# A change to a kernel

A Trainium2 kernel in raw Bass. Each change is traced through the code before it is run; then its result is given, and at the end why.

## The inputs

From the reference program:

~~~python
kernel_name = 'mk_dlrm_tower_d1_rec_r8_7f6306'
~~~

The reference program's inputs, by name, type and shape:

~~~text
r_dense_features: float32 [512, 128]
ids: int32 [512, 26]
tbl_0: float32 [125000, 128]
tbl_1: float32 [1000, 128]
tbl_2: float32 [12500, 128]
tbl_3: float32 [12500, 128]
tbl_4: float32 [12500, 128]
tbl_5: float32 [1250, 128]
tbl_6: float32 [1000, 128]
tbl_7: float32 [12500, 128]
tbl_8: float32 [12500, 128]
tbl_9: float32 [1250, 128]
tbl_10: float32 [12500, 128]
tbl_11: float32 [12500, 128]
tbl_12: float32 [1250, 128]
tbl_13: float32 [12500, 128]
tbl_14: float32 [1000, 128]
tbl_15: float32 [1250, 128]
tbl_16: float32 [1250, 128]
tbl_17: float32 [1250, 128]
tbl_18: float32 [1000, 128]
tbl_19: float32 [1000, 128]
tbl_20: float32 [1000, 128]
tbl_21: float32 [1000, 128]
tbl_22: float32 [1000, 128]
tbl_23: float32 [1250, 128]
tbl_24: float32 [1250, 128]
tbl_25: float32 [1250, 128]
W_top1: float32 [607, 512]
b_top1: float32 [512]
W_top2: float32 [512, 256]
b_top2: float32 [256]
W_top3: float32 [256, 1]
~~~

## The kernel

This version passes the check below.

~~~python
from contextlib import ExitStack
import concourse.bass as bass
from concourse import mybir
F32 = mybir.dt.float32
I32 = mybir.dt.int32
U32 = mybir.dt.uint32
F32R = mybir.dt.float32r
ALU = mybir.AluOpType
ACT = mybir.ActivationFunctionType
P = 128
B = 512
D = 128
F = 26
N = F + 1
TILES = B // P
H1, H2 = 512, 256
QUAD = 32
QUADS = P // QUAD
BLOCKS = P // QUADS
CHUNKS = 4
FIRST_R, LAST_R = 16, 20
REPEAT = LAST_R - FIRST_R + 1
ROWS = N + REPEAT
UNDER = [(0, 0, 4, 21, ROWS), (1, 0, 4, 16, ROWS), (2, 0, 2, 25, ROWS), (2, 2, 4, 10, ROWS), (3, 0, 4, 12, ROWS)]
OVER = [(0, 0, 4, 0, 21), (1, 0, 4, 4, 21), (2, 0, 2, 8, 21), (2, 2, 4, 21, 10), (3, 0, 4, 23, 10)]
TABLE_ROWS = [125000, 1000, 12500, 12500, 12500, 1250, 1000, 12500, 12500, 1250, 12500, 12500, 1250,
              12500, 1000, 1250, 1250, 1250, 1000, 1000, 1000, 1000, 1000, 1250, 1250, 1250]
LOOKED_UP = 11
TP = 125
SPREAD = 112
by_size = sorted(range(F), key=lambda f: TABLE_ROWS[f])
LOOKUPS = by_size[:LOOKED_UP]
GATHERED = by_size[LOOKED_UP:]
SLOT_TABLE = [None] + GATHERED + LOOKUPS
TURNED = 1 + len(GATHERED)
NBLK = [TABLE_ROWS[f] // TP for f in LOOKUPS]
MAX_BLOCKS = max(NBLK)
SIZES = sorted(set(NBLK))
RAW = 3
PARTS = 2
HOT = 16
BY_SCALAR = 2
PER_COMPARE = 4
SUMS = 4
FIRST_HOT = [sum(NBLK[:j]) for j in range(LOOKED_UP)]
BY_VECTOR = [n - BY_SCALAR for n in NBLK]
assert all(TABLE_ROWS[f] % TP == 0 for f in LOOKUPS)
PER_GROUP = 4
GROUPS = [list(range(a, a + PER_GROUP)) for a in range(0, TURNED, PER_GROUP)]
assert TURNED == FIRST_R
NG = len(GROUPS)
TURNS = [(t, g) for t in range(TILES) for g in range(NG)]
QUARTERS = H1 // P
HALVES = 2
HALF = BLOCKS // HALVES
PAIRS = P // 2
KEEP = 2
IDS_PARTS = [(0, 1), (1, 4), (4, LOOKED_UP)]
WEIGHTS_AFTER = 6
LOOK_TURNS = [(step, n) for n in range(LOOKED_UP) for step in ("look", "turn")]
TENSOR_STEPS = LOOK_TURNS + [
    ("products", 0), ("turn", 11), ("products", 1), ("turn", 12), ("layer1", 0), ("turn", 13), ("products", 2),
    ("layer2", 0), ("layer1", 1), ("turn", 14), ("layer3", 0), ("layer2", 1), ("turn", 15), ("products", 3),
    ("layer3", 1), ("layer1", 2), ("layer2", 2), ("layer1", 3), ("layer3", 2), ("layer2", 3), ("layer3", 3),
]
VECTOR_STEPS = [
    ("weights", 0), ("products", 0), ("turn", 11), ("products", 1), ("turn", 12), ("turn", 13), ("products", 2),
    ("turn", 14), ("layer3", 0), ("turn", 15), ("products", 3), ("layer3", 1), ("layer3", 2), ("layer3", 3),
]
SCALAR_STEPS = [
    ("products", 0), ("products", 1), ("layer1", 0), ("products", 2), ("layer2", 0), ("layer1", 1), ("layer2", 1),
    ("products", 3), ("layer1", 2), ("layer2", 2), ("layer1", 3), ("layer2", 3),
]
def product_rows():
    held = {}
    for k, c0, c1, m, rows in UNDER + OVER:
        for c in range(c0, c1):
            for n in range(rows):
                held[c, QUAD * k + n] = (n if n < N else n - N + FIRST_R, m + c - c0)
    where, seen = {}, set()
    for at, (n, m) in sorted(held.items()):
        if n != m and (min(n, m), max(n, m)) not in seen:
            seen.add((min(n, m), max(n, m)))
            where[at] = (n, m)
    assert len(seen) == N * (N - 1) // 2
    return where
def dlrm_tower(nc, dense, idx_rows, ids_look, tables, w1, w2, small, out):
    with ExitStack() as ctx:
        def sb(name, shape, dt=F32):
            return ctx.enter_context(nc.sbuf_tensor(name, shape, dt))
        def psum(name, shape):
            return ctx.enter_context(nc.psum_tensor(name, shape, F32))
        def sem(name):
            return ctx.enter_context(nc.semaphore(name))
        idx = sb("idx", [P, TILES, F], I32)
        dense_rows = sb("dense_rows", [P, TILES, D])
        vecs = sb("vecs", [P, KEEP, TURNED - 1, D])
        vecs_t = sb("vecs_t", [P, TILES, PAIRS, ROWS, 2])
        dense_t = sb("dense_t", [P, TILES, P])
        ident = sb("ident", [P, P])
        w1_sb = sb("w1_sb", [P, 2 + CHUNKS, H1])
        w2_sb = sb("w2_sb", [P, H1 // P, H2])
        small_sb = sb("small_sb", [P, 8])
        b1_col, b2_col, w3_col = small_sb[:, 0:4], small_sb[:, 4:6], small_sb[:, 6:8]
        prods = sb("prods", [P, 2, CHUNKS, P])
        h1 = sb("h1", [P, 2, H1 // P, P])
        h2 = sb("h2", [P, 2, H2 // P, P])
        ids_all = sb("ids_all", [P, LOOKED_UP, B], I32)
        row_of = sb("row_of", [P, len(SIZES), MAX_BLOCKS])
        table = sb("table", [P, RAW, MAX_BLOCKS, D])
        table_hi = sb("table_hi", [P, PARTS, MAX_BLOCKS, D], F32R)
        table_lo = sb("table_lo", [P, PARTS, MAX_BLOCKS, D], F32R)
        one_hot = sb("one_hot", [P, HOT, B], F32R)
        distance = sb("distance", [P, BY_SCALAR, B])
        one = sb("one", [P, 1])
        warm = sb("warm", [P, 1])
        y_sb = distance[0:1, 0, :]
        turned = [psum(f"turned{i}", [P, PER_GROUP, P]) for i in range(2)]
        gram = [psum(f"gram{i}", [P, HALVES, 512]) for i in range(2)]
        gram_cols = [g[:, :, 0:N * HALF].rearrange("p h (m b) -> p h m b", b=HALF) for g in gram]
        looked_up = [g[:, h, :] for h in range(HALVES) for g in gram]
        h1_ps = psum("h1_ps", [P, H1 // P, P])
        h2_ps = psum("h2_ps", [P, H1 // P, P])
        rows_ps = h2_ps[:, 2, 0:len(SIZES) * MAX_BLOCKS].rearrange("p (i c) -> p i c", c=MAX_BLOCKS)
        idx_in = sem("idx_in")
        dense_in = sem("dense_in")
        w_in = sem("w_in")
        ids_in = [sem(f"ids_in{i}") for i in range(len(IDS_PARTS))]
        table_in = [sem(f"table_in{i}") for i in range(RAW)]
        rows_ok = sem("rows_ok")
        hi_ok = sem("hi_ok")
        lo_ok = sem("lo_ok")
        rows_ps_ok = sem("rows_ps_ok")
        one_ok = sem("one_ok")
        hot_dve = sem("hot_dve")
        hot_act = sem("hot_act")
        distance_ok = sem("distance_ok")
        hot_used = sem("hot_used")
        look_out = sem("look_out")
        gathered = [[sem(f"gathered{t}_{g}") for g in range(NG)] for t in range(TILES)]
        ident_zero = sem("ident_zero")
        ident_ok = sem("ident_ok")
        w_dense_ok = sem("w_dense_ok")
        turned_ok = sem("turned_ok")
        slots_act = sem("slots_act")
        slots_dve = sem("slots_dve")
        gram_ok = sem("gram_ok")
        prods_dve = sem("prods_dve")
        prods_act = sem("prods_act")
        h1_ok = sem("h1_ok")
        h1_out = sem("h1_out")
        h2_ok = sem("h2_ok")
        h2_out = sem("h2_out")
        y_ok = sem("y_ok")
        y_out = sem("y_out")
        stored = sem("stored")
        BY_ENGINE = (QUADS // 2) * (len(UNDER) + len(OVER))
        def looked(j):
            return FIRST_HOT[j] + NBLK[j]
        def outs(first, n):
            return sum(2 if i % NG == 0 else 1 for i in range(first, n + 1))
        def turn_is_out(engine, n):
            if n < LOOKED_UP:
                engine.wait_ge(slots_act, outs(0, n))
            else:
                engine.wait_ge(slots_dve, outs(LOOKED_UP, n))
        def load_table(engine, j):
            f = LOOKUPS[j]
            rows = tables[f].rearrange("(p c) d -> p c d", p=TP)
            if j >= RAW:
                engine.wait_ge(lo_ok, j - RAW + 1)
            for a, b in [(0, SPREAD), (SPREAD, TP)]:
                engine.dma_start(table[a:b, j % RAW, 0:NBLK[j], :], rows[a:b]).then_inc(table_in[j % RAW], 16)
        def copy_slots(engine, copy, done, n):
            t, g = TURNS[n]
            engine.wait_ge(turned_ok, n + 1)
            slots = GROUPS[g]
            src = turned[n % 2][:].rearrange("d s (r x) -> d s r x", x=2)
            if g == 0:
                copy(dense_t[:, t, :], turned[n % 2][:, 0, :]).then_inc(done, 1)
            copy(vecs_t[:, t, :, slots[0]:slots[-1] + 1, :].rearrange("d r s x -> d s r x"),
                 src[:, 0:len(slots)]).then_inc(done, 1)
        def copy_products(engine, copy, done, t, quads):
            engine.wait_ge(gram_ok, t + 1)
            if t >= 2:
                engine.wait_ge(h1_ok, t - 1)
            def move(q, k, c0, c1, m, rows):
                src = gram_cols[t % 2][QUAD * q:QUAD * q + rows, :, m:m + c1 - c0, :]
                dst = prods[QUAD * k:QUAD * k + rows, t % 2, c0:c1, QUAD * q:QUAD * (q + 1)]
                return copy(dst.rearrange("p c (h b) -> p c h b", h=HALVES), src.rearrange("p h c b -> p c h b"))
            for q in quads:
                for part in UNDER:
                    move(q, *part).then_inc(done, 1)
            for i, q in enumerate(quads):
                for n, part in enumerate(OVER):
                    engine.wait_ge(done, BY_ENGINE * t + len(UNDER) * i + n + 1)
                    move(q, *part).then_inc(done, 1)
        block = ctx.enter_context(nc.Block())
        @block.sync
        def _(sp):
            def load_ids(i):
                a, b = IDS_PARTS[i]
                sp.dma_start(ids_all[:, a:b, :].rearrange("p j b -> p (j b)"),
                             ids_look[0:1, a * B:b * B].to_broadcast([P, (b - a) * B])).then_inc(ids_in[i], 16)
            sp.dma_start(idx[:], idx_rows).then_inc(idx_in, 16)
            load_ids(0)
            sp.dma_start(dense_rows[:], dense).then_inc(dense_in, 16)
            load_table(sp, 1)
            load_ids(1)
            load_table(sp, 2)
            load_ids(2)
            for j in range(3, LOOKED_UP):
                load_table(sp, j)
                if j == WEIGHTS_AFTER:
                    sp.dma_start(w1_sb[:], w1).then_inc(w_in, 16)
                    sp.dma_start(w2_sb[:], w2).then_inc(w_in, 16)
                    sp.dma_start(small_sb[:], small).then_inc(w_in, 16)
            sp.wait_ge(y_out, TILES)
            sp.dma_start(out.rearrange("b o -> o b"), y_sb).then_inc(stored, 16)
            sp.wait_ge(stored, 16)
        @block.gpsimd
        def _(pool):
            def gather(t, g):
                if t >= KEEP:
                    pool.wait_ge(turned_ok, NG * (t - KEEP) + g + 1)
                for s in GROUPS[g]:
                    if s:
                        f = SLOT_TABLE[s]
                        nc.gpsimd.indirect_dma_start(
                            out=vecs[:, t % KEEP, s - 1, :], out_offset=None, in_=tables[f],
                            in_offset=bass.IndirectOffsetOnAxis(
                                ap=idx[:, t, f:f + 1].bitcast(U32), axis=0),
                        ).then_inc(gathered[t][g], 16)
            for i, nb in enumerate(SIZES):
                nc.gpsimd.iota(row_of[:, i, 0:nb], pattern=[[1, nb]], base=0, channel_multiplier=nb,
                               allow_small_or_imprecise_dtypes=True).then_inc(rows_ok, 1)
            nc.gpsimd.memset(ident[:], 0.0).then_inc(ident_zero, 1)
            pool.wait_ge(ident_zero, 1)
            nc.gpsimd.affine_select(out=ident[:], in_=ident[:], compare_op=ALU.not_equal, fill=1.0, base=0,
                                    pattern=[[-1, P]], channel_multiplier=1).then_inc(ident_ok, 1)
            pool.wait_ge(idx_in, 16)
            for t, g in TURNS:
                gather(t, g)
        @block.tensor
        def _(pe):
            def mlp1(t):
                pe.wait_ge(prods_dve, BY_ENGINE * (t + 1))
                pe.wait_ge(prods_act, BY_ENGINE * (t + 1))
                if t == 0:
                    pe.wait_ge(w_in, 48)
                    pe.wait_ge(w_dense_ok, 1)
                if t >= 1:
                    pe.wait_ge(h1_out, QUARTERS * t)
                for o in range(QUARTERS):
                    cols = slice(o * P, (o + 1) * P)
                    nc.tensor.matmul(h1_ps[:, o, :], w1_sb[:, 0, cols], dense_t[:, t, :], start=True, stop=False)
                    for c in range(CHUNKS):
                        mm = nc.tensor.matmul(h1_ps[:, o, :], w1_sb[:, 2 + c, cols], prods[:, t % 2, c, :],
                                              start=False, stop=(c == CHUNKS - 1))
                mm.then_inc(h1_ok, 1)
            def mlp2(t):
                pe.wait_ge(h1_out, QUARTERS * (t + 1))
                if t >= 1:
                    pe.wait_ge(y_out, t)
                for o in range(H2 // P):
                    for c in range(H1 // P):
                        mm = nc.tensor.matmul(h2_ps[:, o, :], w2_sb[:, c, o * P:(o + 1) * P], h1[:, t % 2, c, :],
                                              start=(c == 0), stop=(c == H1 // P - 1))
                mm.then_inc(h2_ok, 1)
            def mlp3(t):
                pe.wait_ge(h2_out, 2 * (t + 1))
                for c in range(H2 // P):
                    mm = nc.tensor.matmul(h2_ps[0:1, 3, :], w3_col[:, c:c + 1], h2[:, t % 2, c, :],
                                          start=(c == 0), stop=(c == H2 // P - 1))
                mm.then_inc(y_ok, 1)
            def turn(n):
                t, g = TURNS[n]
                slots = GROUPS[g]
                if n == 0:
                    pe.wait_ge(ident_ok, 1)
                    pe.wait_ge(dense_in, 16)
                pe.wait_ge(gathered[t][g], 16 * sum(s > 0 for s in slots))
                if n >= 2:
                    turn_is_out(pe, n - 2)
                for i, s in enumerate(slots):
                    mm = nc.tensor.transpose(turned[n % 2][:, i, :],
                                             vecs[:, t % KEEP, s - 1, :] if s else dense_rows[:, t, :], ident[:])
                mm.then_inc(turned_ok, 1)
            def look_up(j):
                if j >= SUMS:
                    pe.wait_ge(look_out, j - SUMS + 1)
                pe.wait_ge(hi_ok, j + 1)
                for c in range(NBLK[j]):
                    k = FIRST_HOT[j] + c
                    if c < BY_VECTOR[j]:
                        pe.wait_ge(hot_dve, sum(BY_VECTOR[:j]) + c + 1)
                    else:
                        pe.wait_ge(hot_act, BY_SCALAR * j + c - BY_VECTOR[j] + 1)
                    nc.tensor.matmul(looked_up[j % SUMS], table_hi[0:TP, j % PARTS, c, :], one_hot[0:TP, k % HOT, :],
                                     start=(c == 0), stop=False)
                pe.wait_ge(lo_ok, j + 1)
                for c in range(NBLK[j]):
                    k = FIRST_HOT[j] + c
                    nc.tensor.matmul(looked_up[j % SUMS], table_lo[0:TP, j % PARTS, c, :], one_hot[0:TP, k % HOT, :],
                                     start=False, stop=(c == NBLK[j] - 1)).then_inc(hot_used, 1)
            def products(t):
                turn_is_out(pe, min(NG * (t + 1), LOOKED_UP) - 1)
                turn_is_out(pe, NG * (t + 1) - 1)
                if t == 0:
                    pe.wait_ge(look_out, LOOKED_UP)
                if t >= 2:
                    pe.wait_ge(prods_dve, BY_ENGINE * (t - 1))
                    pe.wait_ge(prods_act, BY_ENGINE * (t - 1))
                for blk in range(BLOCKS):
                    for q in range(QUADS):
                        r = QUAD * q + blk
                        x = vecs_t[:, t, r // 2, :, r % 2]
                        mm = nc.tensor.matmul(
                            gram_cols[t % 2][QUAD * q:QUAD * q + ROWS, blk // HALF, :, blk % HALF],
                            x[:, 0:ROWS], x[:, 0:N], start=True, stop=True)
                mm.then_inc(gram_ok, 1)
            for step, i in TENSOR_STEPS:
                if step == "turn":
                    turn(i)
                elif step == "look":
                    look_up(i)
                elif step == "products":
                    products(i)
                elif step == "layer1":
                    mlp1(i)
                elif step == "layer2":
                    mlp2(i)
                else:
                    mlp3(i)
        @block.vector
        def _(dve):
            def copy_y(t):
                dve.wait_ge(y_ok, t + 1)
                nc.vector.tensor_copy(y_sb[:, t * P:(t + 1) * P], h2_ps[0:1, 3, :]).then_inc(y_out, 1)
            def make_one_hot(j):
                for i, (a, b) in enumerate(IDS_PARTS):
                    if j == a:
                        dve.wait_ge(ids_in[i], 16)
                c = 0
                while c < BY_VECTOR[j]:
                    k = FIRST_HOT[j] + c
                    n = min(PER_COMPARE, BY_VECTOR[j] - c, HOT - k % HOT)
                    if k + n > HOT:
                        dve.wait_ge(hot_used, k + n - HOT)
                    nc.vector.tensor_tensor(
                        one_hot[0:TP, k % HOT:k % HOT + n, :], ids_all[0:TP, j:j + 1, :].to_broadcast([TP, n, B]),
                        rows_ps[0:TP, SIZES.index(NBLK[j]), c:c + n].unsqueeze(2).to_broadcast([TP, n, B]),
                        ALU.is_equal).then_inc(hot_dve, n)
                    c += n
            def split_table(j):
                dve.wait_ge(hi_ok, j + 1)
                if j >= PARTS:
                    dve.wait_ge(hot_used, looked(j - PARTS))
                nc.vector.tensor_tensor(table_lo[0:TP, j % PARTS, 0:NBLK[j], :], table[0:TP, j % RAW, 0:NBLK[j], :],
                                        table_hi[0:TP, j % PARTS, 0:NBLK[j], :].bitcast(F32),
                                        ALU.subtract).then_inc(lo_ok, 1)
            nc.vector.memset(one[:], 1.0).then_inc(one_ok, 1)
            dve.wait_ge(rows_ok, len(SIZES))
            for i, nb in enumerate(SIZES):
                nc.vector.tensor_copy(rows_ps[0:TP, i, 0:nb], row_of[0:TP, i, 0:nb]).then_inc(rows_ps_ok, 1)
            dve.wait_ge(rows_ps_ok, len(SIZES))
            for j in range(LOOKED_UP):
                make_one_hot(j)
                split_table(j)
            for step, i in VECTOR_STEPS:
                if step == "turn":
                    copy_slots(dve, nc.vector.tensor_copy, slots_dve, i)
                elif step == "products":
                    copy_products(dve, nc.vector.tensor_copy, prods_dve, i, [0, 1])
                elif step == "weights":
                    dve.wait_ge(w_in, 48)
                    nc.vector.tensor_tensor(w1_sb[:, 0, :], w1_sb[:, 0, :], w1_sb[:, 1, :], ALU.add)\
                        .then_inc(w_dense_ok, 1)
                else:
                    copy_y(i)
        @block.scalar
        def _(act):
            def relu1(t):
                if t == 0:
                    act.wait_ge(w_in, 48)
                if t >= 2:
                    act.wait_ge(h2_ok, t - 1)
                act.wait_ge(h1_ok, t + 1)
                for o in range(H1 // P):
                    nc.scalar.activation(h1[:, t % 2, o, :], h1_ps[:, o, :], ACT.Relu,
                                         bias=b1_col[:, o:o + 1]).then_inc(h1_out, 1)
            def relu2(t):
                if t >= 2:
                    act.wait_ge(y_ok, t - 1)
                act.wait_ge(h2_ok, t + 1)
                for o in range(H2 // P):
                    nc.scalar.activation(h2[:, t % 2, o, :], h2_ps[:, o, :], ACT.Relu,
                                         bias=b2_col[:, o:o + 1]).then_inc(h2_out, 1)
            def table_hi_part(j):
                act.wait_ge(table_in[j % RAW], 32 * (j // RAW + 1))
                if j >= PARTS:
                    act.wait_ge(hot_used, looked(j - PARTS))
                nc.scalar.copy(table_hi[0:TP, j % PARTS, 0:NBLK[j], :], table[0:TP, j % RAW, 0:NBLK[j], :])\
                    .then_inc(hi_ok, 1)
            def slots_of_lookup(j):
                act.wait_ge(hot_used, looked(j))
                s = TURNED + j
                again = s + N - FIRST_R if s <= LAST_R else s
                slots = vecs_t[:, :, :, s:again + 1:N - FIRST_R, :].rearrange("p t r s x -> p s (t r) x")
                sums = looked_up[j % SUMS].rearrange("p (s r x) -> p s r x", s=1, x=2)
                nc.scalar.copy(slots, sums.to_broadcast(slots.shape)).then_inc(look_out, 1)
            def make_one_hot_blocks(j):
                if j == 0:
                    act.wait_ge(rows_ok, len(SIZES))
                for i, (a, b) in enumerate(IDS_PARTS):
                    if j == a:
                        act.wait_ge(ids_in[i], 16)
                for i in range(BY_SCALAR):
                    c = BY_VECTOR[j] + i
                    if j:
                        act.wait_ge(hot_act, BY_SCALAR * (j - 1) + i + 1)
                    at = row_of[0:TP, SIZES.index(NBLK[j]), c:c + 1]
                    nc.scalar.activation(distance[0:TP, i, :], ids_all[0:TP, j, :], ACT.Square, bias=at,
                                         scale=-1.0).then_inc(distance_ok, 1)
                for i in range(BY_SCALAR):
                    k = FIRST_HOT[j] + BY_VECTOR[j] + i
                    act.wait_ge(distance_ok, BY_SCALAR * j + i + 1)
                    if k >= HOT:
                        act.wait_ge(hot_used, k - HOT + 1)
                    nc.scalar.activation(one_hot[0:TP, k % HOT, :], distance[0:TP, i, :], ACT.Relu, bias=one[0:TP],
                                         scale=-1.0).then_inc(hot_act, 1)
            act.wait_ge(one_ok, 1)
            nc.scalar.activation(warm[:], one[:], ACT.Relu)
            load_table(act, 0)
            make_one_hot_blocks(0)
            for j in range(PARTS):
                table_hi_part(j)
            make_one_hot_blocks(1)
            for j in range(LOOKED_UP):
                slots_of_lookup(j)
                if j + PARTS < LOOKED_UP:
                    table_hi_part(j + PARTS)
                    make_one_hot_blocks(j + PARTS)
                copy_slots(act, nc.scalar.copy, slots_act, j)
            for step, t in SCALAR_STEPS:
                if step == "products":
                    copy_products(act, nc.scalar.copy, prods_act, t, [2, 3])
                elif step == "layer1":
                    relu1(t)
                else:
                    relu2(t)
def kernel(**inputs):
    import numpy as np
    import concourse.bacc as bacc
    from concourse.bass_utils import run_bass_kernel_spmd
    nc = bacc.Bacc("TRN2", target_bir_lowering=False, num_devices=1)
    arrays = {}
    def given(name, a):
        a = np.ascontiguousarray(a)
        arrays[name] = a
        return nc.dram_tensor(name, a.shape, mybir.dt.from_np(a.dtype), kind="ExternalInput").ap()
    w = np.asarray(inputs["W_top1"])
    w1 = np.zeros((P, 2 + CHUNKS, H1), w.dtype)
    w1[:, 0] = w[0:D]
    w1[:, 1] = w[w.shape[0] - D:]
    number = {}
    for n in range(N):
        for m in range(n + 1, N):
            number[n, m] = len(number)
    feature = [0] + [1 + f for f in SLOT_TABLE[1:]]
    for (c, p), pair in product_rows().items():
        w1[p, 2 + c] = w[D + number[tuple(sorted(feature[s] for s in pair))]]
    w2 = np.asarray(inputs["W_top2"]).reshape(H1 // P, P, H2).transpose(1, 0, 2)
    cols = [np.asarray(inputs[k]).reshape(-1, P).T for k in ("b_top1", "b_top2", "W_top3")]
    ids = np.asarray(inputs["ids"])
    dense = given("dense", np.asarray(inputs["r_dense_features"]).reshape(TILES, P, D).transpose(1, 0, 2))
    idx_rows = given("idx_rows", ids.reshape(TILES, P, F).transpose(1, 0, 2))
    ids_look = given("ids_look", ids.T[LOOKUPS].reshape(1, LOOKED_UP * B))
    tables = [given(f"tbl_{f}", inputs[f"tbl_{f}"]) for f in range(F)]
    w1 = given("w1", w1)
    w2 = given("w2", w2)
    small = given("small", np.concatenate(cols, axis=1))
    out = nc.dram_tensor("y", (B, 1), F32, kind="ExternalOutput").ap()
    dlrm_tower(nc, dense, idx_rows, ids_look, tables, w1, w2, small, out)
    r = run_bass_kernel_spmd(nc, [arrays], core_ids=[0])
    return r.results[0]["y"]
~~~

## The check

Each version is built for the chip and then run in the instruction-level simulator with its race detector on. The run must end, and the outputs must be finite and agree with the reference within bounds. A version can fail by a data race, a semaphore race, a deadlock, NaN or inf, wrong values, a read of memory that it has not written, or a refusal by the build. The simulator fills memory that was never written with NaN and refuses most reads of bytes that still belong to an earlier tile.

## Change 1, to the kernel above

~~~diff
--- before.py
+++ after.py
@@ -51,25 +51,28 @@
 NG = len(GROUPS)
 TURNS = [(t, g) for t in range(TILES) for g in range(NG)]
 QUARTERS = H1 // P
+PER_BANK = QUARTERS // 2
 HALVES = 2
 HALF = BLOCKS // HALVES
 PAIRS = P // 2
 KEEP = 2
 IDS_PARTS = [(0, 1), (1, 4), (4, LOOKED_UP)]
 WEIGHTS_AFTER = 6
+SPREAD_OVER = 6
+LAYER1 = QUARTERS * (1 + CHUNKS)
 LOOK_TURNS = [(step, n) for n in range(LOOKED_UP) for step in ("look", "turn")]
 TENSOR_STEPS = LOOK_TURNS + [
-    ("products", 0), ("turn", 11), ("products", 1), ("turn", 12), ("layer1", 0), ("turn", 13), ("products", 2),
-    ("layer2", 0), ("layer1", 1), ("turn", 14), ("layer3", 0), ("layer2", 1), ("turn", 15), ("products", 3),
-    ("layer3", 1), ("layer1", 2), ("layer2", 2), ("layer1", 3), ("layer3", 2), ("layer2", 3), ("layer3", 3),
+    ("products", 0), ("turn", 11), ("products", 1), ("products and layer1", 2), ("turn", 12), ("turn", 13),
+    ("turn", 14), ("turn", 15), ("products and layer1", 3), ("layer2", 0), ("layer1", 2), ("layer2", 1),
+    ("layer3", 0), ("layer2", 2), ("layer3", 1), ("layer1", 3), ("layer3", 2), ("layer2", 3), ("layer3", 3),
 ]
 VECTOR_STEPS = [
-    ("weights", 0), ("products", 0), ("turn", 11), ("products", 1), ("turn", 12), ("turn", 13), ("products", 2),
-    ("turn", 14), ("layer3", 0), ("turn", 15), ("products", 3), ("layer3", 1), ("layer3", 2), ("layer3", 3),
+    ("weights", 0), ("products", 0), ("turn", 11), ("products", 1), ("turn", 12), ("turn", 13), ("turn", 14),
+    ("turn", 15), ("products", 2), ("products", 3), ("layer3", 0), ("layer3", 1), ("layer3", 2), ("layer3", 3),
 ]
 SCALAR_STEPS = [
-    ("products", 0), ("products", 1), ("layer1", 0), ("products", 2), ("layer2", 0), ("layer1", 1), ("layer2", 1),
-    ("products", 3), ("layer1", 2), ("layer2", 2), ("layer1", 3), ("layer2", 3),
+    ("products", 0), ("products", 1), ("layer1", 0), ("products", 2), ("layer1", 1), ("layer2", 0),
+    ("products", 3), ("layer1", 2), ("layer2", 1), ("layer2", 2), ("layer1", 3), ("layer2", 3),
 ]
 def product_rows():
     held = {}
@@ -119,9 +122,10 @@
         gram = [psum(f"gram{i}", [P, HALVES, 512]) for i in range(2)]
         gram_cols = [g[:, :, 0:N * HALF].rearrange("p h (m b) -> p h m b", b=HALF) for g in gram]
         looked_up = [g[:, h, :] for h in range(HALVES) for g in gram]
-        h1_ps = psum("h1_ps", [P, H1 // P, P])
-        h2_ps = psum("h2_ps", [P, H1 // P, P])
-        rows_ps = h2_ps[:, 2, 0:len(SIZES) * MAX_BLOCKS].rearrange("p (i c) -> p i c", c=MAX_BLOCKS)
+        h1_ps = [psum(f"h1_ps{i}", [P, H1 // P, P]) for i in range(2)]
+        h2_ps = [turned[o][:, 0, :] for o in range(2)]
+        y_ps = gram[0][0:1, 0, 0:P]
+        rows_ps = h1_ps[1][:, 2, 0:len(SIZES) * MAX_BLOCKS].rearrange("p (i c) -> p i c", c=MAX_BLOCKS)
         idx_in = sem("idx_in")
         dense_in = sem("dense_in")
         w_in = sem("w_in")
@@ -183,7 +187,7 @@
         def copy_products(engine, copy, done, t, quads):
             engine.wait_ge(gram_ok, t + 1)
             if t >= 2:
-                engine.wait_ge(h1_ok, t - 1)
+                engine.wait_ge(h1_ok, 2 * (t - 1))
             def move(q, k, c0, c1, m, rows):
                 src = gram_cols[t % 2][QUAD * q:QUAD * q + rows, :, m:m + c1 - c0, :]
                 dst = prods[QUAD * k:QUAD * k + rows, t % 2, c0:c1, QUAD * q:QUAD * (q + 1)]
@@ -243,34 +247,50 @@
                 gather(t, g)
         @block.tensor
         def _(pe):
+            def layer1(t, n):
+                o, c = divmod(n, 1 + CHUNKS)
+                if n == 0:
+                    pe.wait_ge(prods_dve, BY_ENGINE * (t + 1))
+                    pe.wait_ge(prods_act, BY_ENGINE * (t + 1))
+                    if t == 0:
+                        pe.wait_ge(w_in, 48)
+                        pe.wait_ge(w_dense_ok, 1)
+                if n % (LAYER1 // 2) == 0 and t >= 1:
+                    pe.wait_ge(h1_out, QUARTERS * (t - 1) + o + PER_BANK)
+                cols = slice(o * P, (o + 1) * P)
+                to = h1_ps[o // PER_BANK][:, o % PER_BANK, :]
+                if c == 0:
+                    nc.tensor.matmul(to, w1_sb[:, 0, cols], dense_t[:, t, :], start=True, stop=False)
+                elif n % (LAYER1 // 2) < LAYER1 // 2 - 1:
+                    nc.tensor.matmul(to, w1_sb[:, 1 + c, cols], prods[:, t % 2, c - 1, :], start=False,
+                                     stop=(c == CHUNKS))
+                else:
+                    nc.tensor.matmul(to, w1_sb[:, 1 + c, cols], prods[:, t % 2, c - 1, :], start=False,
+                                     stop=True).then_inc(h1_ok, 1)
             def mlp1(t):
-                pe.wait_ge(prods_dve, BY_ENGINE * (t + 1))
-                pe.wait_ge(prods_act, BY_ENGINE * (t + 1))
+                for n in range(LAYER1):
+                    layer1(t, n)
+            def mlp2(t):
+                if t >= 1:
+                    pe.wait_ge(h2_out, 2 * t)
+                for half in range(2):
+                    for o in range(H2 // P):
+                        for c in range(PER_BANK * half, PER_BANK * (half + 1)):
+                            if o == 0:
+                                pe.wait_ge(h1_out, QUARTERS * t + c + 1)
+                            mm = nc.tensor.matmul(h2_ps[o], w2_sb[:, c, o * P:(o + 1) * P], h1[:, t % 2, c, :],
+                                                  start=(c == 0), stop=(c == H1 // P - 1))
+                        if half == 1:
+                            mm.then_inc(h2_ok, 1)
+            def mlp3(t):
                 if t == 0:
-                    pe.wait_ge(w_in, 48)
-                    pe.wait_ge(w_dense_ok, 1)
-                if t >= 1:
-                    pe.wait_ge(h1_out, QUARTERS * t)
-                for o in range(QUARTERS):
-                    cols = slice(o * P, (o + 1) * P)
-                    nc.tensor.matmul(h1_ps[:, o, :], w1_sb[:, 0, cols], dense_t[:, t, :], start=True, stop=False)
-                    for c in range(CHUNKS):
-                        mm = nc.tensor.matmul(h1_ps[:, o, :], w1_sb[:, 2 + c, cols], prods[:, t % 2, c, :],
-                                              start=False, stop=(c == CHUNKS - 1))
-                mm.then_inc(h1_ok, 1)
-            def mlp2(t):
-                pe.wait_ge(h1_out, QUARTERS * (t + 1))
+                    pe.wait_ge(prods_dve, BY_ENGINE * 3)
+                    pe.wait_ge(prods_act, BY_ENGINE * 3)
                 if t >= 1:
                     pe.wait_ge(y_out, t)
-                for o in range(H2 // P):
-                    for c in range(H1 // P):
-                        mm = nc.tensor.matmul(h2_ps[:, o, :], w2_sb[:, c, o * P:(o + 1) * P], h1[:, t % 2, c, :],
-                                              start=(c == 0), stop=(c == H1 // P - 1))
-                mm.then_inc(h2_ok, 1)
-            def mlp3(t):
-                pe.wait_ge(h2_out, 2 * (t + 1))
                 for c in range(H2 // P):
-                    mm = nc.tensor.matmul(h2_ps[0:1, 3, :], w3_col[:, c:c + 1], h2[:, t % 2, c, :],
+                    pe.wait_ge(h2_out, 2 * t + c + 1)
+                    mm = nc.tensor.matmul(y_ps, w3_col[:, c:c + 1], h2[:, t % 2, c, :],
                                           start=(c == 0), stop=(c == H2 // P - 1))
                 mm.then_inc(y_ok, 1)
             def turn(n):
@@ -303,7 +323,7 @@
                     k = FIRST_HOT[j] + c
                     nc.tensor.matmul(looked_up[j % SUMS], table_lo[0:TP, j % PARTS, c, :], one_hot[0:TP, k % HOT, :],
                                      start=False, stop=(c == NBLK[j] - 1)).then_inc(hot_used, 1)
-            def products(t):
+            def products(t, layer1_of=None):
                 turn_is_out(pe, min(NG * (t + 1), LOOKED_UP) - 1)
                 turn_is_out(pe, NG * (t + 1) - 1)
                 if t == 0:
@@ -318,6 +338,9 @@
                         mm = nc.tensor.matmul(
                             gram_cols[t % 2][QUAD * q:QUAD * q + ROWS, blk // HALF, :, blk % HALF],
                             x[:, 0:ROWS], x[:, 0:N], start=True, stop=True)
+                        done = QUADS * blk + q + 1
+                        if layer1_of is not None and done % SPREAD_OVER == 0 and done // SPREAD_OVER <= LAYER1:
+                            layer1(layer1_of, done // SPREAD_OVER - 1)
                 mm.then_inc(gram_ok, 1)
             for step, i in TENSOR_STEPS:
                 if step == "turn":
@@ -326,6 +349,8 @@
                     look_up(i)
                 elif step == "products":
                     products(i)
+                elif step == "products and layer1":
+                    products(i, i - 2)
                 elif step == "layer1":
                     mlp1(i)
                 elif step == "layer2":
@@ -336,7 +361,7 @@
         def _(dve):
             def copy_y(t):
                 dve.wait_ge(y_ok, t + 1)
-                nc.vector.tensor_copy(y_sb[:, t * P:(t + 1) * P], h2_ps[0:1, 3, :]).then_inc(y_out, 1)
+                nc.vector.tensor_copy(y_sb[:, t * P:(t + 1) * P], y_ps).then_inc(y_out, 1)
             def make_one_hot(j):
                 for i, (a, b) in enumerate(IDS_PARTS):
                     if j == a:
@@ -384,17 +409,18 @@
                 if t == 0:
                     act.wait_ge(w_in, 48)
                 if t >= 2:
-                    act.wait_ge(h2_ok, t - 1)
-                act.wait_ge(h1_ok, t + 1)
+                    act.wait_ge(h2_ok, 2 * (t - 1))
                 for o in range(H1 // P):
-                    nc.scalar.activation(h1[:, t % 2, o, :], h1_ps[:, o, :], ACT.Relu,
+                    if o % PER_BANK == 0:
+                        act.wait_ge(h1_ok, 2 * t + o // PER_BANK + 1)
+                    nc.scalar.activation(h1[:, t % 2, o, :], h1_ps[o // PER_BANK][:, o % PER_BANK, :], ACT.Relu,
                                          bias=b1_col[:, o:o + 1]).then_inc(h1_out, 1)
             def relu2(t):
                 if t >= 2:
                     act.wait_ge(y_ok, t - 1)
-                act.wait_ge(h2_ok, t + 1)
                 for o in range(H2 // P):
-                    nc.scalar.activation(h2[:, t % 2, o, :], h2_ps[:, o, :], ACT.Relu,
+                    act.wait_ge(h2_ok, 2 * t + o + 1)
+                    nc.scalar.activation(h2[:, t % 2, o, :], h2_ps[o], ACT.Relu,
                                          bias=b2_col[:, o:o + 1]).then_inc(h2_out, 1)
             def table_hi_part(j):
                 act.wait_ge(table_in[j % RAW], 32 * (j // RAW + 1))
~~~

### Trace

**Step 1: hunks in order.**
- Constants: PER_BANK = 2, SPREAD_OVER = 6, LAYER1 = 4·5 = 20. All three step lists are reordered, and "products and layer1" is new.
- PSUM: h1_ps becomes two tensors of one bank each. h2_ps aliases `turned[0]` and `turned[1]`, y_ps aliases bank 0 of `gram[0]`, and rows_ps moves to `h1_ps[1][:, 2, ...]`.
- copy_products waits for h1_ok at 2(t-1).
- `layer1(t, n)` is new, mlp1 loops over it, mlp2 works in halves over two banks, and mlp3 has new waits.
- `products` takes `layer1_of`, and the dispatch gains a branch.
- copy_y reads y_ps. relu1 and relu2 wait in finer counts of h1_ok and h2_ok.

**Step 2: PSUM space and operands.** turned takes 2 banks (4·128·4 = 2048 bytes each), gram 4 and h1_ps 2, so 8 banks as before. Each layer output is 128 fp32 columns inside one bank. TensorE writes them, ScalarE reads h1 and h2, and VectorE reads y, all legal. rows_ps takes 2·10 = 20 columns starting at column 256 of its bank. SBUF does not change.

**Step 3: rows_ps.** VectorE writes these bytes at its start and waits for rows_ps_ok before the one-hots read them. Can layer1 reach that bank during the reads? The first write to `h1_ps[1]` is layer1(0, 10). At n = 0, TensorE has already waited for `w_dense_ok, 1`, which VectorE raises after all its one-hots. look_up also waits on every hot_dve count. Those two waits keep the bank apart.

**Step 4: layer1 indices and flags.** n = 0 gives o = 0, c = 0: w1 block 0, dense_t, start=True. n = 1 gives c = 1: w1 block 2, prods chunk 0. n = 4 gives block 5, chunk 3, stop. n = 9 has o = 1, c = 4 and falls into the else branch, which increments h1_ok. n = 10 has o = 2, bank 1, column block 0. n = 19 increments again. That is two increments per t.

In one bank, o = 1 starts only after o = 0 has finished accumulating, so clearing the written-bits loses nothing. The gram matmuls in between use other banks, and the bits belong to a bank, so they leave h1's groups alone. products issues 32·4 = 128 matmuls, and 6·20 = 120 fits, so all 20 layer1 pieces are issued.

**Step 5: are h1_ps banks free on reuse?** For t = 1, n = 0 waits for h1_out ≥ 0+0+2 = 2, meaning bank 0's two relus are done. n = 10 waits for 0+2+2 = 4. For t = 3 the values are 10 and 12. relu1(t) waits for h1_ok at 2t+1 before bank 0 and 2t+2 before bank 1. ScalarE's queue is strict FIFO and each count is raised on completion, so a bank is never shared between a write and a read.

**Step 6: prods reuse.** copy_products(2) overwrites `prods[:, 0]`, which layer1(0) reads. Its wait is h1_ok ≥ 2, both halves of layer1(0). For t = 3 it is 4. layer1(2) waits for prods counts of 20·3 = 60, and layer1(3) for 80.

**Step 7: gram reuse.** products(2) waits for both prods counts at 20, so gram[0] has been read. products(3) waits for 40, so gram[1] has been read. The embedded layer1(0) and layer1(1) need exactly those same prods counts. products(2) also needs turns up to 11. It waits for slots_act through turn 10 and slots_dve ≥ outs(11, 11) = 1. VectorE copies turn 11 before products 1.

**Step 8: h2 in the turned banks.** The last readers of these banks are the VectorE copies of turns 14 and 15. Does mlp2(0) follow them? It comes after products(3), whose `turn_is_out(pe, NG * (t + 1) - 1)` is turn_is_out(15): outs(11, 15) = 1+2+1+1+1 = 6, every increment that VectorE makes. The banks are free, and dense_t for t = 3 is written too.

In mlp2, half 0 runs o = 0 with c = 0, 1 in turned[0], then o = 1 in turned[1]. Half 1 adds c = 2, 3 to each. Two groups are open together, but in different banks, so neither start flag clears the other's bits. h2_ok rises twice per t, first for o = 0 and then for o = 1, matching relu2's 2t+o+1. mlp2(1) waits for h2_out ≥ 2, so both outputs have been read. w2_sb is covered by the earlier w_in ≥ 48.

Each h1 part is waited for at o = 0 with 4t+c+1, and o = 1 of the same half follows on the same queue.

**Step 9: y in gram[0].** Its last earlier user is products(2), read by VectorE for quadrants 0, 1 and by ScalarE for 2, 3. mlp3(0) waits for both prods counts at `BY_ENGINE * 3` = 60. Copies of products 3 read gram[1], other banks. Later mlp3(t) waits for y_out ≥ t, so copy_y(t-1) has read the bank. y_ok rises after c = 1, whose start flag is false, so the sum is whole. y_sb still lies in distance; ScalarE's reads of it are ordered through hot_act, TensorE and y_ok.

**Step 10: SBUF double buffers.** relu1(2) overwrites h1[0] after h2_ok ≥ 2, both outputs of mlp2(0). relu1(3) waits for 4. relu2(2) waits for y_ok ≥ 1 and relu2(3) for 2, so the h2 slot was consumed by mlp3(0) and mlp3(1). mlp3 waits for 2t+c+1 per part.

**Step 11: can the queues block each other?**
- TensorE issues products 0, turn 11, products 1. VectorE and ScalarE copy 0 and 1. products 2 with layer1 0 then proceeds.
- ScalarE does relu1(0), then copies products 2 at gram_ok 3. VectorE first copies turns 12 to 15, whose transposes depend only on gathers, slots_act and slots_dve of two turns earlier.
- products 3 with layer1 1 needs h1_out 2 and 4, from relu1(0), already queued ahead.
- ScalarE: relu1(1), relu2(0) (mlp2(0) follows products 3 and needs only h1_out 1 to 4), products 3, relu1(2). TensorE's layer1(2) needs prods 60 and h1_out 6 and 8, available.
- mlp2(1) needs h2_out 2 and h1_out 5 to 8, from relu2(0) and relu1(1). relu2(1) feeds mlp2(2)'s wait for 4. mlp3(0) gives y_ok 1, which relu2(2) needs, and precedes mlp2(2).
- mlp3(1) needs y_out 1. VectorE reaches copy_y(0) after products 3, which needs only gram_ok 4 and h1_ok 4.
- layer1(3) needs prods 80 and h1_out 12; relu1(3) needs h2_ok 4 and sits after relu2(2). mlp3(2) needs h2_out 6 from relu2(2). mlp2(3) needs h1_out 16 from relu1(3). The chain reaches y_out = 4 and the store.

Gathers of t = 3 wait for turned_ok up to 8, all inside the lookup phase.

**Step 12: semaphore meanings.** h1_ok, h2_ok and y_ok are raised by TensorE only, whose matmuls complete in program order. h1_out and h2_out are raised by ScalarE only, and prods_dve and prods_act by one engine each. No threshold can be met by a different producer, and nothing is cleared.

**Step 13: weighing.** No fault has been found. The riskiest new access is the first mlp2 write into the turned banks, closed by `turn_is_out(pe, NG * (t + 1) - 1)` in products(3). Next is y_ps over gram[0], closed by `pe.wait_ge(prods_act, BY_ENGINE * 3)` and its VectorE twin. The forecast is that the version passes.

Verdict before the run: it passes the check (chance of passing: 92 in 100).

### Result

The version passed the check. It also gave the right result on a Trainium2 chip.

## Why change 1 passed

A near version failed with a data race:

~~~text
PsumBankConflict: PSUM bank conflict (core 0): Activation READ(h1_ps) and the earlier PE WRITE(h1_ps) both use PSUM bank 6, partitions 0-31, and nothing orders them: the earlier instruction is PE instruction #534 and engine Activation is only synchronized with PE instructions through #527.
Prior Instruction I-984 :  PE Matmult out=[dt.float32@h1_ps_set+128:[[512, 128], [1, 128]]] in=[dt.float32@dense_t_set:[[512, 128], [1, 128]], dt.float32@w1_sb_set+128:[[3072, 128], [1, 128]]] start_tensor_calc=True stop_tensor_calc=False tile_size=(128, 128) tile_position=(0, 0) 
[cut]
~~~

From that version to this one (the hunks that bear on the fault; 6 others are left out):

~~~diff
--- before.py
+++ after.py
@@ -52,4 +52,5 @@
 TURNS = [(t, g) for t in range(TILES) for g in range(NG)]
 QUARTERS = H1 // P
+PER_BANK = QUARTERS // 2
 HALVES = 2
 HALF = BLOCKS // HALVES
@@ -122,7 +123,8 @@
         gram_cols = [g[:, :, 0:N * HALF].rearrange("p h (m b) -> p h m b", b=HALF) for g in gram]
         looked_up = [g[:, h, :] for h in range(HALVES) for g in gram]
-        h1_ps = psum("h1_ps", [P, H1 // P, P])
-        h2_ps = psum("h2_ps", [P, H1 // P, P])
-        rows_ps = h2_ps[:, 2, 0:len(SIZES) * MAX_BLOCKS].rearrange("p (i c) -> p i c", c=MAX_BLOCKS)
+        h1_ps = [psum(f"h1_ps{i}", [P, H1 // P, P]) for i in range(2)]
+        h2_ps = [turned[o][:, 0, :] for o in range(2)]
+        y_ps = gram[0][0:1, 0, 0:P]
+        rows_ps = h1_ps[1][:, 2, 0:len(SIZES) * MAX_BLOCKS].rearrange("p (i c) -> p i c", c=MAX_BLOCKS)
         idx_in = sem("idx_in")
         dense_in = sem("dense_in")
@@ -254,15 +256,16 @@
                         pe.wait_ge(w_in, 48)
                         pe.wait_ge(w_dense_ok, 1)
-                if c == 0 and t >= 1:
-                    pe.wait_ge(h1_out, QUARTERS * (t - 1) + o + 1)
+                if n % (LAYER1 // 2) == 0 and t >= 1:
+                    pe.wait_ge(h1_out, QUARTERS * (t - 1) + o + PER_BANK)
                 cols = slice(o * P, (o + 1) * P)
+                to = h1_ps[o // PER_BANK][:, o % PER_BANK, :]
                 if c == 0:
-                    nc.tensor.matmul(h1_ps[:, o, :], w1_sb[:, 0, cols], dense_t[:, t, :], start=True, stop=False)
-                elif c < CHUNKS:
-                    nc.tensor.matmul(h1_ps[:, o, :], w1_sb[:, 1 + c, cols], prods[:, t % 2, c - 1, :],
-                                     start=False, stop=False)
+                    nc.tensor.matmul(to, w1_sb[:, 0, cols], dense_t[:, t, :], start=True, stop=False)
+                elif n % (LAYER1 // 2) < LAYER1 // 2 - 1:
+                    nc.tensor.matmul(to, w1_sb[:, 1 + c, cols], prods[:, t % 2, c - 1, :], start=False,
+                                     stop=(c == CHUNKS))
                 else:
-                    nc.tensor.matmul(h1_ps[:, o, :], w1_sb[:, 1 + c, cols], prods[:, t % 2, c - 1, :],
-                                     start=False, stop=True).then_inc(h1_ok, 1)
+                    nc.tensor.matmul(to, w1_sb[:, 1 + c, cols], prods[:, t % 2, c - 1, :], start=False,
+                                     stop=True).then_inc(h1_ok, 1)
             def mlp1(t):
                 for n in range(LAYER1):
@@ -404,6 +412,7 @@
                     act.wait_ge(h2_ok, 2 * (t - 1))
                 for o in range(H1 // P):
-                    act.wait_ge(h1_ok, QUARTERS * t + o + 1)
-                    nc.scalar.activation(h1[:, t % 2, o, :], h1_ps[:, o, :], ACT.Relu,
+                    if o % PER_BANK == 0:
+                        act.wait_ge(h1_ok, 2 * t + o // PER_BANK + 1)
+                    nc.scalar.activation(h1[:, t % 2, o, :], h1_ps[o // PER_BANK][:, o % PER_BANK, :], ACT.Relu,
                                          bias=b1_col[:, o:o + 1]).then_inc(h1_out, 1)
             def relu2(t):
~~~

The easiest place to break is layer 1's PSUM output, where TensorE fills `o + 1` while ScalarE reads `o`.

In the near version `h1_ps` was one bank. Each finished `o` raised `h1_ok`, and `relu1` waited only for `QUARTERS * t + o + 1`. The message names that pair: ScalarE's read of h1_ps against the PE write to `h1_ps_set+128`, the starting matmul of o = 1, with bank 6 shared. The gap from #527 to #534 fits: the piece n = 4 that raised the count, six gram matmuls (`SPREAD_OVER = 6`), then n = 5. Disjoint columns do not help. The PSUM page's rule is per bank and 32-partition quadrant, and the message enforces it.

Here `h1_ps` is two tensors of 2048 bytes per partition, one bank each. `h1_ok` rises only at n = 9 and n = 19, when a bank's two outputs are done. `act.wait_ge(h1_ok, 2 * t + o // PER_BANK + 1)` then admits the reads. While ScalarE reads bank 0, TensorE writes the other. Reuse is held by `pe.wait_ge(h1_out, QUARTERS * (t - 1) + o + PER_BANK)`: 2 and 4 for t = 1, 10 and 12 for t = 3. The passing run and the correct chip result agree with this.

The trace in hindsight. Steps 4 and 5 decided it: `h1_ok` is raised once per finished bank, and each bank is rewritten only after both of its relus. The recounted values hold: 8 banks, 120 of 128 matmuls, `BY_ENGINE` = 20, `outs(11, 15)` = 6, and waits of 2, 4, 10 and 12.

The result settles the two aliasing doubts of steps 8 and 9, `h2_ps` over `turned` and `y_ps` over `gram[0]`, and the queue order walked in step 11. Step 13 ranked those aliases as the riskiest accesses, whereas the near run broke at the bank hand-over that step 5 closes. No step rested on left-out lines or a guess.

To carry over. When a PSUM result is handed to another engine in pieces, check that the semaphore rises only after the producer's last write to that bank and that reuse waits for all its readers, because disjoint columns of one bank and quadrant still conflict.
